# A change to a kernel

A Trainium2 kernel in raw Bass. Each change is traced through the code before it is run; then its result is given, and at the end why.

## The inputs

The reference program's inputs, by name, type and shape:

~~~text
x: float32 [3125, 32]
src: int32 [100000]
dst: int32 [100000]
edge_attr_4: float32 [100000, 4]
L0_gnn_W1: float32 [64, 64]
L0_gnn_b1: float32 [64]
L0_gnn_W2: float32 [64, 128]
L0_gnn_b2: float32 [128]
L0_gnn_W3: float32 [128, 64]
L0_gnn_b3: float32 [64]
L0_gnn_W4: float32 [64, 32]
L0_gnn_b4: float32 [32]
L2_gnn_weight: float32 [32, 32]
L2_gnn_bias: float32 [32]
L3_gnn_Wl1: float32 [32, 256]
L3_gnn_Wr1: float32 [32, 256]
L3_gnn_att1: float32 [8, 32]
L3_gnn_b1: float32 [32]
L3_gnn_g1: float32 [32]
L3_gnn_be1: float32 [32]
L3_gnn_Wl2: float32 [32, 256]
L3_gnn_Wr2: float32 [32, 256]
L3_gnn_att2: float32 [8, 32]
L3_gnn_b2: float32 [32]
L3_gnn_g2: float32 [32]
L3_gnn_be2: float32 [32]
L3_gnn_Wl3: float32 [32, 256]
L3_gnn_Wr3: float32 [32, 256]
L3_gnn_att3: float32 [8, 32]
L3_gnn_b3: float32 [32]
L3_gnn_g3: float32 [32]
L3_gnn_be3: float32 [32]
~~~

## The kernel

This version passes the check below. Parts that the changes do not touch are left out, as marked.

~~~python
from contextlib import ExitStack
import numpy as np
import concourse.bass as bass
from concourse import mybir
ALU = mybir.AluOpType
ACT = mybir.ActivationFunctionType
AX = mybir.AxisListType
F32 = mybir.dt.float32
BF16 = mybir.dt.bfloat16
I32 = mybir.dt.int32
F16 = mybir.dt.float16
P = 128
# ... lines 13 to 32 left out
CHUNKS = SLOTS // CHUNK
# ... lines 34 to 36 left out
SPAN = 512
HALF_W = 13
FOLD = SPAN // P
GROUPS = -(-W // FOLD)
DENSE = [g for g in range(G) if 6 * g % 13 >= 7]
PLAIN = [g for g in range(G) if 6 * g % 13 < 7]
LEAD = 24
ND, NP, NS = len(DENSE), len(PLAIN), 4 * len(DENSE)
# ... lines 45 to 58 left out
def build(nc, x, edge_blocks, L0, W_gcn, b_gcn, gat, out):
    with ExitStack() as ctx:
        def sb(name, shape, dt=F32):
            return ctx.enter_context(nc.sbuf_tensor(name, shape, dt))
        def sem(name):
            return ctx.enter_context(nc.semaphore(name))
        ps = ctx.enter_context(nc.psum_tensor("ps", [P, 8, 512], F32))
# ... lines 66 to 91 left out
        lanes = sb("lanes", [P, FOLD])
# ... lines 93 to 97 left out
        ones = sb("ones", [P, P])
# ... lines 99 to 128 left out
        first_hot = sb("first_hot", [P, CHUNKS])
        first_old = sb("first_old", [P, CHUNKS])
        lane = sb("lane", [P, 1])
# ... lines 132 to 182 left out
        bt0 = [o0[:, 1424 + 2048 * k:1424 + 2048 * (k + 1)].bitcast(BF16).rearrange("p (k n e) -> p k n e", k=FOLD, n=8)
# ... lines 184 to 188 left out
        rline = [o0[:, 512 * k:512 * (k + 1)].bitcast(F16) for k in range(2)]
        bt = [o0[:, 1024 + 2048 * k:1024 + 2048 * (k + 1)].bitcast(BF16).rearrange("p (k e) -> p k e", k=FOLD)
# ... lines 191 to 205 left out
        bt1 = [o0[:, 2560 + 1024 * k:2560 + 1024 * (k + 1)].bitcast(BF16).rearrange("p (k n e) -> p k n e", k=FOLD, n=4)
# ... lines 207 to 227 left out
        weights_in, weights_zeroed = sem("weights_in"), sem("weights_zeroed")
        edges_in = sem("edges_in")
        wins_read = sem("wins_read")
        dst_floated, signs_summed = sem("dst_floated"), sem("signs_summed")
        wins_spread, wins_summed = sem("wins_spread"), sem("wins_summed")
        lasts_found, lasts_spread = sem("lasts_found"), sem("lasts_spread")
        consts_made = sem("consts_made")
        weights_made = sem("weights_made")
        counts_made = sem("counts_made")
        counts_summed = sem("counts_summed")
        steps_made = sem("steps_made")
        blocks_in = sem("blocks_in")
        blocks_floated = sem("blocks_floated")
        slots_turned = sem("slots_turned")
        slots_copied = sem("slots_copied")
        flags_spread = sem("flags_spread")
        flags_turned = sem("flags_turned")
        flags_copied = sem("flags_copied")
        table_ready = sem("table_ready")
        table_stored = sem("table_stored")
        idx_made = sem("idx_made")
        gathered = [sem(f"gathered{b}") for b in range(3)]
        rows_in3 = [sem(f"rows_in3_{b}") for b in range(3)]
        x0_stored, x0_in = sem("x0_stored"), sem("x0_in")
        hot_made = sem("hot_made")
        d_in = [sem(f"d_in{b}") for b in range(2)]
        r0_in = [sem(f"r0_in{b}") for b in range(2)]
        bt0_made, one0_read, one0_picked, one0_kept = sem("bt0_made"), sem("one0_read"), sem("one0_picked"), sem("one0_kept")
        x0_made, tab0_kept = sem("x0_made"), sem("tab0_kept")
        hot_stored = [sem(f"hot_stored{b}") for b in range(2)]
# ... lines 258 to 264 stand in the diff
        heads_made, tails_turned = sem("heads_made"), sem("tails_turned")
        carry_made, cols_turned = sem("carry_made"), sem("cols_turned")
        d_made, lasts_made, e_made = sem("d_made"), sem("lasts_made"), sem("e_made")
        weight_made, fall_made, fdiag_made = sem("weight_made"), sem("fall_made"), sem("fdiag_made")
        weight_turned, lasts_turned, endmax_copied = sem("weight_turned"), sem("lasts_turned"), sem("endmax_copied")
        fall_spread = sem("fall_spread")
# ... lines 271 to 277 stand in the diff
        h2_summed, h2_made = sem("h2_summed"), sem("h2_made")
        h3_summed, h3_made = sem("h3_summed"), sem("h3_made")
        agg_summed = sem("agg_summed")
        acc_added = sem("acc_added")
        src_abs, src_hot, grp_hot = sem("src_abs"), sem("src_hot"), sem("grp_hot")
        degree_step, degree_summed = sem("degree_step"), sem("degree_summed")
        r_made, r_stored = sem("r_made"), sem("r_stored")
        r1_in = [sem(f"r1_in{b}") for b in range(2)]
        bt1_made, one_read, one_picked, one_kept = sem("bt1_made"), sem("one_read"), sem("one_picked"), sem("one_kept")
        tab_kept = sem("tab_kept")
        r_in = [sem(f"r_in{b}") for b in range(2)]
        dhot_in = [sem(f"dhot_in{b}") for b in range(2)]
        rows_in4 = [sem(f"rows_in{q}") for q in range(4)]
        bt_made, dense_read, picked_made = sem("bt_made"), sem("dense_read"), sem("picked_made")
        found_made = sem("found_made")
        dense_summed, dense_added = sem("dense_summed"), sem("dense_added")
        plain_hot, plain_summed, plain_added = sem("plain_hot"), sem("plain_summed"), sem("plain_added")
        z_summed = sem("z_summed")
        px_made = sem("px_made")
        root_asked, root_done = sem("root_asked"), sem("root_done")
        small_asked, small_turned, small_copied = sem("small_asked"), sem("small_turned"), sem("small_copied")
        small_summed = sem("small_summed")
        zn_summed, zn_read = sem("zn_summed"), sem("zn_read")
        y_asked, y_folded, y_turned, y_copied, y_summed = sem("y_asked"), sem("y_folded"), sem("y_turned"), sem("y_copied"), sem("y_summed")
        bn_asked, bn_summed = sem("bn_asked"), sem("bn_summed")
        xq_turned, xq_made, squared = sem("xq_turned"), sem("xq_made"), sem("squared")
        scaled, norm_turned, x_given, tab_copied = sem("scaled"), sem("norm_turned"), sem("x_given"), sem("tab_copied")
        h3_biased, linked = sem("h3_biased"), sem("linked")
        out_stored = sem("out_stored")
        block = ctx.enter_context(nc.Block())
# ... lines 308 to 336 left out
        def pool_convolution(pool, pas):
            if pas == 1:
# ... lines 339 to 342 left out
            pool.wait_ge(table_stored, 16 * (pas + 1))
            for p_, g in enumerate(PLAIN):
                at = (pas - 1) * NP + p_
                if at >= 4:
                    pool.wait_ge(plain_summed, at - 3)
                for j in range(8):
                    read = (8 * p_ + j - LEAD) * NS // (8 * NP)
                    if read > 0:
                        pool.wait_ge(dense_read, (pas - 1) * NS + read)
# ... lines 352 to 355 left out
        def _(pool):
            pool.iota(iota[:, :], [[1, P]], 0, 0, allow_small_or_imprecise_dtypes=True).then_inc(consts_made, 1)
            pool.memset(ones[:, :], 1.0).then_inc(consts_made, 1)
            pool.wait_ge(consts_made, 2)
            pool.affine_select(ident[:, :], ones[:, :], [[-1, P]], ALU.is_equal, 0.0, 0, 1).then_inc(consts_made, 1)
# ... lines 361 to 363 left out
            pool.iota(lane[:, :], [[0, 1]], 0, 1, allow_small_or_imprecise_dtypes=True).then_inc(consts_made, 1)
# ... lines 365 to 384 left out
        def sp_pass0(sp):
# ... lines 386 to 395 left out
            def sources_for(c):
                if c >= CHUNKS:
                    return
                if c >= 2:
                    sp.wait_ge(bt0_made, FOLD * (c - 1))
# ... lines 401 to 431 left out
        def sp_attention(sp, l):
# ... lines 433 to 438 left out
                for half in range(2):
                    at = 512 * (n % 2)
                    sp.dma_start(turned[:, b, 512 * half:512 * (half + 1)],
                                 turned_dram[8 * c + 4 * half + n // 2, :, at:at + 512]).then_inc(halves_in[b], 16)
            def hot_for(k):
                b, c, n = k % 2, k // 8, piece_of(k)
                if k >= 2:
                    sp.wait_ge(att_summed, 4 * (l * G + k - 1))
                for half in range(2):
                    at = 512 * (n % 2)
                    sp.dma_start(hot[:, b, 4 * half:4 * half + 4, :].rearrange("p j n -> p (j n)"),
                                 hot_dram[8 * c + 4 * half + n // 2, :, at:at + 512]).then_inc(hot_in[b], 16)
            def numbers_for(c):
                if c >= CHUNKS:
                    return
                at = l * CHUNKS + c
                if at >= 2:
                    sp.wait_ge(bt1_made, FOLD * (at - 1))
                first = CHUNK * c + CHUNK // 2 + 4 * PIECE + PIECE - 1
                sp.dma_start(rline1[at % 2].rearrange("p (n e) -> p n e", n=4),
                             r_dram.rearrange("a (f e) -> (a f) e", f=2)[first:first + 13:4, :].partition_broadcast(P)
                             ).then_inc(r1_in[at % 2], 16)
            numbers_for(0)
            rows_for(0)
            rows_for(1)
            numbers_for(1)
            for u in range(G + LAG):
                if u % 8 == 5:
                    numbers_for(u // 8 + 2)
                if u + 2 < G:
# ... lines 469 to 480 stand in the diff
            sp.wait_ge(table_stored, 16 * (pas + 1))
            for d, g in enumerate(DENSE):
                at = (pas - 1) * ND + d
                b = at % 2
                if d >= 2:
                    numbers_of(sp, pas, d)
                if at >= 2:
                    sp.wait_ge(dense_summed, 4 * (at - 1))
                sp.dma_start(dhot[b].rearrange("p j n -> p (j n)"), hot_dram[g, :, :]).then_inc(dhot_in[b], 16)
        def store_table(sp, n):
            sp.wait_ge(table_ready, n + 1)
            sp.wait_ge(tab_copied, n)
            sp.dma_start(table.rearrange("(w p) c -> p w c", p=P), tab[:, :, :]).then_inc(table_stored, 16)
        weights = [
            (w1[0:C, 0:HID], L0[0][C:2 * C, :]), (w1[2 * C:3 * C, HID:P], L0[0][C:2 * C, :]),
            (w1[C:2 * C, 0:HID], L0[0][0:C, :]), (w1[3 * C:4 * C, HID:P], L0[0][0:C, :]),
            (w1less[C:2 * C, :], L0[0][C:2 * C, :]), (w1less[3 * C:4 * C, :], L0[0][C:2 * C, :]),
            (w2[0:HID, 0, :], L0[2]), (w2[HID:P, 1, :], L0[2]), (w3[:, :], L0[4]), (w4[0:HID, :], L0[6]), (w4[HID:P, :], L0[6]),
            (bcol[0:HID, 0:1], L0[1].rearrange("(p a) -> p a", a=1)),
            (bcol[HID:P, 0:1], L0[1].rearrange("(p a) -> p a", a=1)),
            (bcol[:, 1:2], L0[3].rearrange("(p a) -> p a", a=1)),
            (b3row[:, :], L0[5].partition_broadcast(P)), (b4row[:, :], L0[7].partition_broadcast(P)),
            *[(wg[q * C:(q + 1) * C, :], W_gcn) for q in range(4)], (bgrow[:, :], b_gcn.partition_broadcast(P)),
        ]
        for l, (Wl, Wr, att, bias, gamma, beta) in enumerate(gat):
            flat = att.rearrange("h c -> (h c)")
            weights += [(wcat[l][k * C:(k + 1) * C, k // 2, 0:HC], (Wl, Wr)[k % 2]) for k in range(4)]
            weights += [(attblk[l][hh * C:(hh + 1) * C, t, 3 * H + 4 * t + hh:3 * H + 4 * t + hh + 1],
                         att[4 * t + hh, :].rearrange("(p a) -> p a", a=1))
                        for t in range(2) for hh in range(4)]
            weights += [(wsum[l][q * C:(q + 1) * C, 0:HC], (Wr, Wl)[q % 2]) for q in range(4)]
            weights += [(attrow[l][:, :], flat.partition_broadcast(P))]
            weights += [(chan[l][q * C:(q + 1) * C, k:k + 1], v.rearrange("(p a) -> p a", a=1))
                        for q in range(4) for k, v in enumerate((bias, gamma, beta))]
            weights += [(brow[l][:, k, :], v.partition_broadcast(P)) for k, v in enumerate((bias, gamma, beta))]
# ... lines 516 to 518 left out
        def _(sp):
# ... lines 520 to 552 left out
            sp.wait_ge(bt1_made, FOLD * CHUNKS * LAYERS)
# ... lines 554 to 558 left out
        def act_pass0(act):
            for s in range(G + 1):
                if s > 0:
                    act.wait_ge(h1_summed, s)
                    act.activation(h1, ps[:, 4, :], ACT.Relu, bias=bcol[:, 0:1]).then_inc(h1_made, 1)
                    act.wait_ge(h2_summed, s)
                    act.activation(h2, ps[:, 5:7, :].rearrange("p k c -> p (k c)"), ACT.Relu, bias=bcol[:, 1:2]
# ... lines 566 to 569 left out
        def act_attention(act, l):
# ... lines 571 to 577 left out
            def leaky(g, t):
# ... lines 579 to 581 left out
                for side in range(2):
                    act.activation(rz[g % 2][:, 2 * t + side, :], ps[:, Z + side, :], ACT.Relu).then_inc(rz_made, 1)
# ... lines 584 to 596 left out
                    act.wait_ge(l_summed, 4 * (l * G + 8 * done + 8))
                    act.activation(lg, ps[:, LG, :], ACT.Copy).then_inc(lg_copied, 1)
                if phase == 2 and 0 <= done < CHUNKS:
                    act.wait_ge(lasts_turned, l * CHUNKS + done + 1)
                    act.activation(endmax, ps[:, MISC, :], ACT.Copy).then_inc(endmax_copied, 1)
                    act.wait_ge(endmax_copied, l * CHUNKS + done + 1)
                    weights_of(8 * done)
                if u < G:
                    leaky(u, 0)
                k = u + 1 - LAG
                if 0 <= k < G and k % 8 != 0:
                    weights_of(k)
                if u < G:
                    leaky(u, 1)
                if phase == 1 and 0 <= done < CHUNKS:
                    act.wait_ge(d_made, l * CHUNKS + done + 1)
                    act.activation(weight, weight, ACT.Exp).then_inc(weight_made, 1)
                    act.wait_ge(e_made, l * CHUNKS + done + 1)
                    act.activation(fall[:, :], fall[:, :], ACT.Exp).then_inc(fall_made, 1)
                if u + 1 < G:
                    keep(u + 1)
                    turn(u + 1)
        def act_degree(act):
            for g in range(G):
                b = g % 2
                if g >= 2:
                    act.wait_ge(degree_step, g - 1)
                for j in range(8):
                    last_ = act.activation(srchot[:, b, j, 0:P], iota[:, :], ACT.Abs, bias=src_b[:, 8 * g + j:8 * g + j + 1])
                last_.then_inc(src_abs, 1)
# ... lines 627 to 632 stand in the diff
                act.activation(nodeT[0:rows_, k:k + c], ps[0:rows_, k // 512, k % 512:k % 512 + c], ACT.Copy
                               ).then_inc(small_copied, 1)
        def act_table(act, n):
            act.wait_ge(x_given, n)
            act.activation(tab[:, :, 0:C], (T1[:, :, :] if n < 3 else X[:, :, :]), ACT.Copy).then_inc(tab_copied, 1)
        def act_root(act, n):
            act.wait_ge(root_asked, n + 1)
            act.activation(root[:, 0:powers[n].shape[1]], powers[n], ACT.Sqrt).then_inc(root_done, 1)
        @block.scalar
        def _(act):
            act.wait_ge(dst_floated, 1)
            for w in range(HALF_W, W):
                if w > HALF_W:
                    act.wait_ge(signs_summed, w - HALF_W)
                act.activation(signs, dst_all, ACT.Sign, bias=win[:, 11, w:w + 1], accum_out=win[:, 12, w:w + 1]
                               ).then_inc(signs_summed, 1)
            act.wait_ge(weights_zeroed, 2 + 3 * LAYERS)
            for dst, srcw in weights[0::2]:
                act.dma_start(dst, srcw).then_inc(weights_in, 16)
            act.wait_ge(r_made, 1)
            for g in range(4):
                ns = min(P, STEPS - P * g)
                act.wait_ge(slots_turned, 4 + g + 1)
                for r, to in enumerate((prevf, nextf)):
                    for hf in range(2):
                        k = 2 * r + hf
                        act.activation(to.rearrange("p (s f) -> p s f", f=2)[:, P * g:P * g + ns, hf],
                                       ps[:, 2 * g + 1, k * P:k * P + ns], ACT.Copy).then_inc(slots_copied, 1)
            act.wait_ge(lasts_found, 1)
            for q in range(PIECE):
                act.activation(spreads[1].rearrange("p (c q) r h -> p c q r h", c=CHUNKS)[:, :, q, :, :],
                               last.rearrange("p (c r q) -> p c q r", c=CHUNKS, r=PIECES)[:, :, q, :].unsqueeze(3).broadcast_to(
                                   [P, CHUNKS, PIECES, H]), ACT.Copy, scale=-BIG).then_inc(lasts_spread, 1)
            for n in range(2 * Q // 4):
                act.wait_ge(flags_turned, n + 1)
                tile = (newF, newR)[n // (Q // 4)]
                k = n % (Q // 4)
                act.activation(tile[:, 4 * k:4 * k + 4, :].rearrange("p g e -> p (g e)"), ps[:, n % 8, :], ACT.Copy
                               ).then_inc(flags_copied, 1)
            act_pass0(act)
            act_small(act, 0)
            for n in range(2):
# ... lines 675 to 683 stand in the diff
            act.wait_ge(xq_turned, 1)
            for to, of in ((XQ[:, 0:512], ps[:, 2, :]), (XQ[:, 512:768], ps[:, 3, 0:256]), (XQ[0:C, 768:896], ps[0:C, 3, 256:384])):
                act.activation(to, of, ACT.Copy).then_inc(xq_made, 1)
            for l in range(LAYERS):
                if l > 0:
                    act_table(act, 3 + l)
                act_attention(act, l)
                act.wait_ge(exp_asked, l + 1)
                act.activation(selfcol[:, 0:2, :, :], selfcol[:, 0:2, :, :], ACT.Exp).then_inc(exp_done, 1)
                for n in range(YT):
                    c = min(4, 2 * W - 4 * n) * P
                    act.wait_ge(y_turned, l * YT + n + 1)
                    act.activation(yT[:, 512 * n:512 * n + c], ps[:, 1 + n % 6, 0:c], ACT.Copy).then_inc(y_copied, 1)
                act.wait_ge(scaled, 2 * l + 1)
                for k, (p_, a, b) in enumerate(((P, 0, 768), (C, 768, 768 + LAST))):
                    act.activation(YJ[0:p_, a:b], YC[0:p_, a:b], ACT.Square, bias=bn[0:p_, 0, 0:1],
                                   accum_out=bn[0:p_, 2, k:k + 1]).then_inc(squared, 1)
                act_root(act, 5 + l)
                if l < LAYERS - 1:
                    act.wait_ge(scaled, 2 * l + 2)
                    for p_, a, b in ((P, 0, 768), (C, 768, 896)):
                        act.activation(XQ[0:p_, a:b], YC[0:p_, a:b], ACT.Identity, bias=chan[l][0:p_, 2:3]).then_inc(xq_made, 1)
            act_root(act, 5 + LAYERS)
        def pe_pass0(pe):
            def read_one(g):
                c, n = g // 8, g % 8
                pe.wait_ge(bt0_made, FOLD * (c + 1))
                if g > 0:
                    pe.wait_ge(one0_picked, g)
                for k in range(FOLD):
                    cols = len(range(k, W, FOLD)) * C
                    for s in range(3):
                        mm = pe.matmul(ps[:, 1, 0:cols], bt0[c % 2][:, k, n, :], tab0[:, k::FOLD, s * C:(s + 1) * C],
                                       start=(k == 0 and s == 0), stop=(k == FOLD - 1 and s == 2), skip_group_check=True)
# ... lines 718 to 753 left out
                    at = j * P
                    mm = pe.matmul(ps[:, 7, j * HID:(j + 1) * HID], h2[:, at:at + P], w3[:, :], start=True, stop=True)
                mm.then_inc(h3_summed, 1)
            def sums(g):
                pe.wait_ge(h3_made, g + 1)
                pe.wait_ge(hot_made, g + 1)
                pe.wait_ge(acc_added, 4 * g)
                for j in range(8):
                    k = j // 2
                    mm = pe.matmul(ps[:, 2, k * (HID + 1):(k + 1) * (HID + 1)], hot[:, g % 2, j, :], h3[:, j, :],
                                   start=(j % 2 == 0), stop=(j % 2 == 1))
                mm.then_inc(agg_summed, 1)
            pe.wait_ge(tab0_kept, 1)
            read_one(0)
            read_one(1)
            for s in range(G + 2):
                if 0 <= s - 1 < G:
                    first_layer(s - 1)
                if s + 2 < G:
                    read_one(s + 2)
                if 0 <= s - 1 < G:
                    second_layer(s - 1)
                if s >= 2:
                    sums(s - 2)
                if s < G:
                    rows_in(s)
                if 0 <= s - 1 < G:
                    third_layer(s - 1)
        def pe_convolution(pe, pas):
            base, dbase = (pas - 1) * NP, (pas - 1) * ND
# ... lines 784 to 790 stand in the diff
                    at = (2 * (i % 4) + j) * P
                    for k in range(FOLD):
                        n = len(range(k, W, FOLD)) * C
                        for s in range(3):
                            mm = pe.matmul(ps[:, GB + i % 2, 224 * j:224 * j + n], bt[b][:, k, at:at + P],
                                           tabparts[:, k::FOLD, (2 + s) * C:(3 + s) * C],
                                           start=(k == 0 and s == 0), stop=(k == FOLD - 1 and s == 2),
                                           skip_group_check=True)
                mm.then_inc(dense_read, 1)
            def sum_dense(i):
                d = dbase + i // 4
                b = d % 2
                pe.wait_ge(dhot_in[b], 16 * (d // 2 + 1))
                pe.wait_ge(found_made, 4 * dbase + i + 1)
                if 4 * dbase + i > 1:
                    pe.wait_ge(dense_added, 4 * dbase + i - 1)
                for j in range(2):
                    at = 2 * (i % 4) + j
                    mm = pe.matmul(ps[:, DB[i % 2], 0:C], dhot[b][:, at, :], found32[:, b, at, :], start=(j == 0),
                                   stop=(j == 1))
                mm.then_inc(dense_summed, 1)
            def sum_plain(p_):
                at = base + p_
                pe.wait_ge(plain_hot, at + 1)
                pe.wait_ge(rows_in4[at % 4], 128 * (at // 4 + 1))
                if at >= 2:
                    pe.wait_ge(plain_added, 4 * (at - 1))
                for j in range(8):
                    k = j // 2
                    mm = pe.matmul(ps[:, at % 2, k * 3 * C:(k + 1) * 3 * C], hotb[:, at % 2, j, :],
# ... lines 821 to 829 left out
            pe.wait_ge(table_ready, pas + 1)
            if pas == 1:
# ... lines 832 to 835 left out
            for n, (kind, i) in enumerate(ITEMS):
# ... lines 837 to 842 left out
                while pas == 1 and counted < G and counted * len(ITEMS) < (n + 1) * G:
# ... lines 844 to 846 left out
            if pas == 1:
                pe.matmul(ps[:, DEG, 0:W], zeros[:, 0:P], zeros[:, 0:W], start=False, stop=True,
                          skip_group_check=True).then_inc(degree_summed, 1)
        def pe_attention(pe, l):
# ... lines 851 to 902 left out
            def read_one(g):
                c, m = g // 8, g % 8 // 2
                at = l * CHUNKS + c
                pe.wait_ge(bt1_made, FOLD * (at + 1))
                if l * G + g > 1:
                    pe.wait_ge(one_picked, (l * G + g) // 2)
                for k in range(FOLD):
                    cols = len(range(k, W, FOLD)) * C
                    for s in range(3):
                        mm = pe.matmul(ps[:, AG, 272:272 + cols], bt1[at % 2][:, k, m, :],
                                       tabC[:, k::FOLD, s * C:(s + 1) * C], start=(k == 0 and s == 0),
                                       stop=(k == FOLD - 1 and s == 2), skip_group_check=True)
# ... lines 915 to 942 left out
            for u in range(G + LAG):
# ... lines 944 to 963 left out
                if phase == 2 and ends and done > 0:
                    pe.wait_ge(fdiag_made, at + 1)
                    pe.wait_ge(endmax_copied, at + 1)
                    pe.matmul(ps[:, MISC, 0:H], ones[0:H, :], fdiag[:, :], start=True, stop=True).then_inc(fall_spread, 1)
# ... lines 968 to 1062 left out
        def _(pe):
            pe.wait_ge(consts_made, 6)
            pe.wait_ge(counts_made, 1)
            pe.matmul(ps[:, 0, 0:W - 1], ones[:, :], win[:, 0, 1:W], start=True, stop=True).then_inc(counts_summed, 1)
            pe.wait_ge(wins_spread, 4)
            pe.matmul(ps[:, 1, :], ones[:, :], spread_win, start=True, stop=True).then_inc(wins_summed, 1)
# ... lines 1069 to 1094 left out
            pe.matmul(ps[:, 2, 0:2 * CHUNKS], ones[0:1, :], firsts[:, :, :].rearrange("p a b -> p (a b)"),
                      start=True, stop=True).then_inc(firsts_spread, 1)
# ... lines 1097 to 1112 left out
        def _(v):
# ... lines 1114 to 1120 left out
            def ts(o, a, s1, s2, op0, op1=ALU.bypass):
                link(v.tensor_scalar(o, a, s1, s2, op0, op1))
            def stt(o, a, s_, b, op0, op1):
                link(v.scalar_tensor_tensor(o, a, s_, b, op0, op1))
            def cp(o, a):
                link(v.tensor_copy(o, a))
            asked = [0]
            def rsqrt():
# ... lines 1129 to 1136 left out
                ts(t_, t_, -0.5, 1.5, ALU.mult, ALU.add)
                tt(x_, r_, t_, ALU.mult)
            def layernorm(of):
                mean, var = nodecol[:, 1, :], nodecol[:, 2, :]
                link(v.tensor_reduce(mean, of, AX.X, ALU.add))
                ts(mean, mean, 1.0 / C, None, ALU.mult)
# ... lines 1143 to 1145 left out
                ts(var, var, 1.0 / C, EPS, ALU.mult, ALU.add)
                rsqrt()
                tt(X[:, :, :], T2[:, :, :], wide(var, C), ALU.mult)
            def give_table(of, first=False):
                hi, mid, lo = (tabparts[:, :, (2 + k) * C:(3 + k) * C] for k in range(3))
                if first:
                    cp(tab[:, :, 0:C], of)
                else:
                    v.sem_inc(x_given, 1)
                cp(hi, of)
                tt(T2[:, :, :], of, hi, ALU.subtract)
                cp(mid, T2[:, :, :])
# ... lines 1158 to 1170 left out
            ts(win[:, 11, 0:W], iota[:, 0:W], -float(P), 0.5, ALU.mult, ALU.add)
            cp(dst_all, dst_i)
# ... lines 1173 to 1176 left out
            ts(win[:, 0, HALF_W:W], win[:, 12, HALF_W:W], -0.5, 512.0, ALU.mult, ALU.add)
# ... lines 1178 to 1183 left out
            cp(before[:, 1:W], ps[:, 0, 0:W - 1])
            cp(win_i[:, 0, :], before)
            ts(win_i[:, 0, :], win_i[:, 0, :], 8, None, ALU.arith_shift_right)
            cp(blk0, win_i[:, 0, :])
            ts(win_i[:, 1, :], before, float(BLOCK - 1), None, ALU.add)
            ts(win_i[:, 1, :], win_i[:, 1, :], 8, None, ALU.arith_shift_right)
            cp(blk1, win_i[:, 1, :])
# ... lines 1191 to 1194 left out
            link(v.tensor_tensor_scan(ends[:, 0:W], ones[:, 0:W], steps[:, 0:W], 0.0, ALU.mult, ALU.add))
            link(v.memset(starts[:, 0:1], 0.0))
            cp(starts[:, 1:W + 1], ends[:, 0:W])
# ... lines 1198 to 1204 left out
            ts(blk4, blk4, float(BLOCKS - 1), 0.0, ALU.min, ALU.max)
            cp(block_no[:, :], blk4)
# ... lines 1207 to 1210 left out
            ts(below[:, :], win4, -float(P), None, ALU.mult)
# ... lines 1212 to 1216 left out
            for k in range(FOLD):
                ts(lanes[:, k:k + 1], lane[:, 0:1], float(P * k), None, ALU.add)
            cp(identb[:, :], ident[:, :])
            ts(step_tmp, step_win, float(W - 1), None, ALU.min)
# ... lines 1221 to 1225 left out
            cp(packed[:, :], code)
            v.wait_ge(blocks_in, 64)
            for g in range(4):
                cp(blocks_f[:, g, :], blocks_i[:, g, :])
            v.sem_inc(blocks_floated, 1)
            for g in range(4):
                ts(r_int, blocks_i[:, g, 0:BLOCK], SPAN - 1, None, ALU.bitwise_and)
                cp(r_half[:, g, :], r_int)
            for g in range(4):
                ts(d_half[:, g, :], blocks_f[:, g, BLOCK:2 * BLOCK], below[:, g:g + 1], None, ALU.add)
            v.sem_inc(r_made, 1)
            for r, to in enumerate((src, dstf)):
                for g in range(4):
                    ns = min(P, STEPS - P * g)
                    v.wait_ge(slots_turned, g + 1)
                    for hf in range(2):
                        k = r * 2 + hf
                        cp(to.rearrange("p (s f) -> p s f", f=2)[:, P * g:P * g + ns, hf], ps[:, 2 * g, k * P:k * P + ns])
                if r == 0:
                    cp(idx[:, :], src)
# ... lines 1246 to 1252 left out
            for q in range(PIECE):
                ts(to[:, :, q, :, :], of[:, :, q, :].unsqueeze(3).broadcast_to([P, CHUNKS, PIECES, H]), -BIG, None, ALU.mult)
# ... lines 1255 to 1257 left out
            ts(sltmp, dloc[:, :], 0.0, None, ALU.is_ge)
            stt(valid, dloc[:, :], float(P - 1), sltmp, ALU.is_le, ALU.mult)
            ts(gone, valid, 1.0, BIG, ALU.subtract, ALU.mult)
            slint = sltmp.bitcast(I32)
            cp(slint, src)
            ts(slint, slint, 9, None, ALU.arith_shift_right)
            cp(valid, slint)
            tt(spanhot0, wide(valid.rearrange("p (g j) -> p g j", j=8)[:, :, 7], GROUPS), down(iota[:, 0:GROUPS], G), ALU.is_equal)
# ... lines 1266 to 1275 left out
            cp(ps[:, 3, 0:P], iota[:, :])
            link(v.memset(acc[:, :, 0:HID + 1], 0.0))
            def pairs_code():
                pairs = step_tmp[0:1, 0:STEPS].rearrange("p (c a b m k) -> p a k b c m", c=CHUNKS, a=2, b=2, m=4)
                codes = win[0:1, 0:4, :].rearrange("p a b -> p (a b)")[:, 0:G].rearrange("p (c m b) -> p b c m", m=4, b=2)
                for b in range(2):
# ... lines 1282 to 1285 left out
                    cp(packed2[:, :].rearrange("p (c m b) -> p b c m", m=4, b=2)[:, b, :, :], code)
            def turned0(g):
# ... lines 1288 to 1292 left out
                v.tensor_scalar(turned[:, b, :], dline[b], lanes[:, 0:1], None, ALU.is_equal).then_inc(turned_made, 1)
            def hot0(g):
# ... lines 1295 to 1300 left out
                v.tensor_tensor(hot[:, b, :, :], wide(dloc[:, 8 * g:8 * g + 8], P), down(ps[:, 3, 0:P], 8),
                                ALU.is_equal).then_inc(hot_made, 1)
            def stationary0(c, k):
# ... lines 1304 to 1307 left out
                v.tensor_scalar(bt0[c % 2][:, k, :, :].rearrange("p n e -> p (n e)"), rline0[c % 2], lanes[:, k:k + 1],
                                None, ALU.is_equal).then_inc(bt0_made, 1)
# ... lines 1310 to 1339 left out
            def prepare0(n):
# ... lines 1341 to 1343 left out
                if n == 1:
                    cp(slint, src)
                    ts(slint, slint, 7, None, ALU.arith_shift_right)
                    cp(src_a, slint)
# ... lines 1348 to 1350 left out
                if n == 3:
                    cp(slint, src)
                    ts(slint, slint, 9, None, ALU.arith_shift_right)
                    cp(grp, slint)
                if 4 <= n < 4 + CHUNKS:
                    c = n - 4
                    ones_of = grp.rearrange("p (c a b m j) -> p c a b m j", c=CHUNKS, a=2, b=2, m=4)[:, :, 1, 1, :, PIECE - 1]
                    tt(spanhot[:, 4 * c:4 * c + 4, :], wide(ones_of[:, c, :], GROUPS), down(iota[:, 0:GROUPS], 4), ALU.is_equal)
                if n == 17:
                    ts(lastmask[:, :], lastmask[:, :], float(LAST), None, ALU.is_lt)
                if 18 <= n < 22:
                    q = n - 18
                    at = slice(q * C, (q + 1) * C)
                    cp(alike[at, :].rearrange("p (k c) -> p k c", k=4), down(ident[at, at], 4))
                if 22 <= n < 22 + LAYERS:
                    at = attblk[n - 22][:, :, 3 * H:4 * H]
                    ts(at, at, 0.8, None, ALU.mult)
                if 26 <= n < 26 + 4 * LAYERS:
# ... lines 1369 to 1371 left out
                    if part == 1:
                        for k in range(2):
                            link(v.tensor_reduce(wcat[l][:, k, HC:ZC], tmp2[:, k, :].rearrange("p (h c) -> p h c", h=H),
                                                 AX.X, ALU.add))
                            cp(linblk[l][64 * k:64 * k + 64, 3 * H:4 * H], wcat[l][64 * k:64 * k + 64, k, HC:ZC])
# ... lines 1377 to 1379 left out
                    if part == 3:
                        stt(tmp, wsum[l][:, 0:HC], 0.2, attrow[l][:, :], ALU.mult, ALU.mult)
                        link(v.tensor_reduce(wsum[l][:, HC:ZC], tmp.rearrange("p (h c) -> p h c", h=H), AX.X, ALU.add))
                        ts(attrow[l][:, :], attrow[l][:, :], 0.8, None, ALU.mult)
# ... lines 1384 to 1388 left out
                if n == 54:
                    cp(firsts[:, 0, :], dloc[0:1, :].rearrange("p (c s) -> p c s", c=CHUNKS)[:, :, 0])
                    ts(firsts[:, 1, :], newF[0:1, :, :].rearrange("p (c q) e -> p c (q e)", c=CHUNKS)[:, :, 0], -1.0, None,
# ... lines 1392 to 1397 left out
            for k in range(FOLD):
# ... lines 1399 to 1417 left out
            cp(count, acc[:, :, HID])
            v.sem_inc(small_asked, 1)
            ts(most, count, 1.0, None, ALU.max)
            link(v.reciprocal(inv, most))
            cp(rs, most)
            ts(empty[:, :], count, 0.0, -BIG, ALU.is_equal, ALU.mult)
            tt(T1[:, :, :], wide(count, C), down(b4row[:, :], W), ALU.mult)
            tt(T1[:, :, :], T1[:, :, :], wide(inv, C), ALU.mult)
            tt(T1[:, :, :], T1[:, :, :], X[:, :, :], ALU.add)
            rsqrt()
            ts(dis, count, 0.0, None, ALU.is_gt)
            tt(dis, dis, rs, ALU.mult)
            summed = acc[:, :, GROUPS * C:(GROUPS + 1) * C]
            def gcn(pas):
                base, dbase = (pas - 1) * NP, (pas - 1) * ND
                order = [(acc_zeroed, pas)]
                def found(g):
                    code = v.value_load(packed[0:1, g:g + 1], min_val=0, max_val=(1 << 20) - 1)
                    return [window_of(v, code, k) for k in range(4)]
                def add(w, cols, of, made, count):
                    at = acc[:, bass.ds(w, 1), 0:cols].rearrange("p a c -> p (a c)")
                    v.wait_ge(*order[0])
                    v.tensor_tensor(at, at, of, ALU.add).then_inc(made, 1)
                    order[0] = (made, count)
                def stationary(d, k):
                    if d >= dbase + ND:
                        return
                    b = d % 2
                    if k == 0:
                        v.wait_ge(r_in[b], 16 * (d // 2 + 1))
                        if d >= 2:
                            v.wait_ge(dense_read, 4 * (d - 1))
                            v.wait_ge(picked_made, 4 * (d - 1))
# ... lines 1451 to 1457 stand in the diff
                    v.tensor_tensor(picked[d % 2][:, at:at + 2, :, :],
                                    ps[:, GB + i % 2, 0:2 * GROUPS * C].rearrange("p (j g c) -> p j g c", j=2, g=GROUPS),
                                    gmask[:, d % 2, at:at + 2, :].unsqueeze(3).broadcast_to([P, 2, GROUPS, C]), ALU.mult
                                    ).then_inc(picked_made, 1)
                    v.wait_ge(picked_made, 4 * dbase + i + 1)
                    if d >= 2:
                        v.wait_ge(dense_summed, 4 * (d - 1))
                    v.tensor_reduce(found32[:, d % 2, at:at + 2, :], picked[d % 2][:, at:at + 2, :, :].rearrange(
                        "p j g c -> p j c g"), AX.X, ALU.add).then_inc(found_made, 1)
                windows = {}
                def add_dense(i):
                    if i % 4 == 0:
                        windows["dense"] = found(DENSE[i // 4])
                    v.wait_ge(dense_summed, 4 * dbase + i + 1)
                    add(windows["dense"][i % 4], C, ps[:, DB[i % 2], 0:C], dense_added, 4 * dbase + i + 1)
                def plain_one_hot(p_):
                    if p_ >= NP:
                        return
                    at, g = base + p_, PLAIN[p_]
                    v.tensor_tensor(hotb[:, at % 2, :, :], wide(dloc[:, 8 * g:8 * g + 8], P), down(ps[:, IOTA, 0:P], 8),
                                    ALU.is_equal).then_inc(plain_hot, 1)
                def add_plain(p_):
                    at = base + p_
                    ws = found(PLAIN[p_])
                    v.wait_ge(plain_summed, at + 1)
                    for k, w in enumerate(ws):
                        add(w, 3 * C, ps[:, at % 2, k * 3 * C:(k + 1) * 3 * C], plain_added, 4 * at + k + 1)
                def degree_groups(g):
                    if g >= 2:
                        v.wait_ge(degree_step, g - 1)
                    v.tensor_tensor(srchot[:, g % 2, :, P:P + W], wide(src_a[:, 8 * g:8 * g + 8], W),
                                    down(ps[:, IOTA, 0:W], 8), ALU.is_equal).then_inc(grp_hot, 1)
                def begin():
                    if pas == 1:
                        cp(ps[:, IOTA, 0:P], iota[:, :])
                        degree_groups(0)
                        degree_groups(1)
                    for k in range(FOLD):
                        stationary(dbase, k)
                    plain_one_hot(0)
                def run():
                    counted = 2
                    for n, (kind, i) in enumerate(ITEMS):
                        if kind == "dense":
                            stationary(dbase + i // 4 + 1, i % 4)
                            pick(i)
                            if i > 0:
                                add_dense(i - 1)
                        else:
                            plain_one_hot(i + 1)
                            add_plain(i)
                        while pas == 1 and counted < G and (counted - 2) * len(ITEMS) < (n + 1) * G:
                            degree_groups(counted)
                            counted += 1
                    add_dense(NS - 1)
                    v.wait_ge(*order[0])
                    link(v.tensor_reduce(summed, acc[:, :, 0:3 * C].rearrange("p w (k c) -> p w c k", k=3), AX.X, ALU.add))
                return begin, run
            begin, run = gcn(1)
            begin()
            v.wait_ge(small_summed, 1)
            for w, o in out_parts(2):
                tt(T2[:, w, :].rearrange("p (i q) c -> p i q c", q=o.shape[2]), o,
                   inv[:, w].rearrange("p (i q) -> p i q", q=o.shape[2]).unsqueeze(3).broadcast_to(o.shape), ALU.mult)
            tt(T1[:, :, :], T1[:, :, :], T2[:, :, :], ALU.add)
            for b in range(2):
                v.wait_ge(hot_stored[b], 16 * HALF)
            layernorm(T1[:, :, :])
            tt(T1[:, :, :], X[:, :, :], wide(dis, C), ALU.mult)
            give_table(T1[:, :, :])
            run()
            tt(T1[:, :, :], summed, wide(dis, C), ALU.mult)
            tt(T1[:, :, :], T1[:, :, :], X[:, :, :], ALU.add)
            layernorm(T1[:, :, :])
            v.wait_ge(degree_summed, 1)
            ts(out_rs, ps[:, 7, 0:W], 1.0, None, ALU.max)
            rsqrt()
            tt(T1[:, :, :], X[:, :, :], wide(out_rs, C), ALU.mult)
            give_table(T1[:, :, :])
            begin, run = gcn(2)
            v.wait_ge(firsts_spread, 1)
            ts(first_hot[:, :], ps[:, 2, 0:CHUNKS], lane[:, 0:1], None, ALU.is_equal)
            cp(first_old[:, :], ps[:, 2, CHUNKS:2 * CHUNKS])
            begin()
            run()
            tt(T1[:, :, :], summed, wide(rs, C), ALU.mult)
            v.sem_inc(small_asked, 1)
            v.wait_ge(small_summed, 2)
            for w, o in out_parts(4):
                tt(T2[:, w, :].rearrange("p (i q) c -> p i q c", q=o.shape[2]), o,
                   bgrow[:, :].unsqueeze(1).unsqueeze(1).broadcast_to(o.shape), ALU.add)
            stt(T1[:, :, :], T2[:, :, :], 0.0, X[:, :, :], ALU.max, ALU.add)
            layernorm(T1[:, :, :])
            def stationary_one(l, c, k):
                at = l * CHUNKS + c
                if k == 0:
                    v.wait_ge(r1_in[at % 2], 16 * (at // 2 + 1))
                    if at >= 2:
                        v.wait_ge(one_read, 4 * (at - 1))
                v.tensor_scalar(bt1[at % 2][:, k, :, :].rearrange("p n e -> p (n e)"), rline1[at % 2], lanes[:, k:k + 1],
                                None, ALU.is_equal).then_inc(bt1_made, 1)
            def pick_one(l, g):
                at = (l * G + g) // 2
                v.wait_ge(one_read, at + 1)
                if at > 0:
                    v.wait_ge(one_kept, at)
                v.tensor_tensor(cand, ps[:, AG, 272:272 + GROUPS * C].rearrange("p (g c) -> p g c", g=GROUPS),
                                wide(spanhot[:, g // 2, :], C), ALU.mult).then_inc(one_picked, 1)
                v.wait_ge(one_picked, at + 1)
                v.tensor_reduce(xs[:, (g // 8) % 2, g % 8, 7, 0:C], cand.rearrange("p g c -> p c g"), AX.X, ALU.add
                                ).then_inc(one_kept, 1)
            def attention(l):
                def found(k):
                    code = v.value_load(packed2[0:1, k:k + 1], min_val=0, max_val=(1 << 20) - 1)
                    return [window_of(v, code, i) for i in range(4)]
                def weigh(k, side):
# ... lines 1574 to 1613 left out
                def exchange(c):
# ... lines 1615 to 1617 left out
                    cp(ahead[:, :, :, 1:PIECES + 1], got[:, 0, :, :, :])
                    cp(behind[:, :, :, 0:PIECES], got[:, 1, :, :, :])
# ... lines 1620 to 1625 left out
                    cp(rows_[:, 0, :, :], state[:, 0, :, 0:PIECES])
                    cp(rows_[:, 1, :, :], state[:, 1, :, 1:PIECES + 1])
                    if c < CHUNKS - 1:
                        cp(ahead[:, 0, :, 0:1], state[:, 0, :, PIECES:PIECES + 1])
# ... lines 1630 to 1632 left out
                def settle(c):
                    at = l * CHUNKS + c
                    v.wait_ge(cols_turned, 2 * at + 2)
                    cp(carrycol[:, :], ps[:, MISC, 0:2])
# ... lines 1637 to 1643 left out
                    v.tensor_scalar(fall[:, :], fall[:, :], 0.0, first_old[0:H, c:c + 1], ALU.min, ALU.mult).then_inc(e_made, 1)
                for u in range(8, G + LAG):
# ... lines 1646 to 1649 left out
                    if phase == 2 and ends and c > 0:
                        v.wait_ge(fall_spread, l * (CHUNKS - 1) + c)
                        ts(fscale[:, :], ps[:, MISC, 0:H], first_hot[:, c:c + 1], 1.0, ALU.mult, ALU.add)
# ... lines 1653 to 1706 left out
            for l in range(LAYERS):
                give_table(X[:, :, :])
                v.tensor_copy(tabC, tabparts[:, :, 2 * C:5 * C]).then_inc(tab_kept, 1)
                for k in range(FOLD):
# ... lines 1711 to 1760 left out
                for k, (p_, a, b) in enumerate(sizes):
# ... lines 1762 to 1765 left out
                    if l < LAYERS - 1:
                        ts(to, of, chan[l][0:p_, 0:1], None, ALU.add)
# ... lines 1768 to 1774 left out
                ts(bn[:, 0, 0:1], ps[:, 1, 0:1], -1.0 / N, None, ALU.mult)
# ... lines 1776 to 1781 left out
                ts(bn[:, 1, 0:1], ps[:, 2, 0:1], 1.0 / N, EPS, ALU.mult, ALU.add)
                rsqrt()
                tt(bn[:, 1, 0:1], bn[:, 1, 0:1], chan[l][:, 1:2], ALU.mult)
                for p_, a, b in ((P, 0, 768), (C, 768, 768 + LAST)):
                    ts(YC[0:p_, a:b], YC[0:p_, a:b], bn[0:p_, 0, 0:1], bn[0:p_, 1, 0:1], ALU.add, ALU.mult)
# ... lines 1787 to 1824 left out
~~~

## The check

Each version is built for the chip and then run in the instruction-level simulator with its race detector on. The run must end, and the outputs must be finite and agree with the reference within bounds. A version can fail by a data race, a semaphore race, a deadlock, NaN or inf, wrong values, a read of memory that it has not written, or a refusal by the build. The simulator fills memory that was never written with NaN and refuses most reads of bytes that still belong to an earlier tile.

## Change 1, to the kernel above

~~~diff
--- before.py
+++ after.py
@@ -258,7 +258,7 @@
         hot_in = [sem(f"hot_in{q}") for q in range(2)]
         firsts_made, firsts_spread = sem("firsts_made"), sem("firsts_spread")
         acc_zeroed = sem("acc_zeroed")
-        att_spread = sem("att_spread")
+        bt_apart, bt2_made = sem("bt_apart"), sem("bt2_made")
         halves_in = [sem(f"halves_in{b}") for b in range(2)]
         x_made, xt_ready, xs_kept = sem("x_made"), sem("xt_ready"), sem("xs_kept")
         rz_made, l_summed, lg_copied = sem("rz_made"), sem("l_summed"), sem("lg_copied")
@@ -271,7 +271,6 @@
         pm_made, att_summed, att_added = sem("pm_made"), sem("att_summed"), sem("att_added")
         turned_made = sem("turned_made")
         turned_stored = [sem(f"turned_stored{b}") for b in range(2)]
-        turned_in = [sem(f"turned_in{b}") for b in range(2)]
         xwin_in = [sem(f"xwin_in{b}") for b in range(2)]
         xT_copied = sem("xT_copied")
         h1_summed, h1_made = sem("h1_summed"), sem("h1_made")
@@ -469,12 +468,14 @@
                     rows_for(u + 2)
                 if 0 <= u + 2 - LAG < G:
                     hot_for(u + 2 - LAG)
+        def stationary_there(d):
+            return (bt_made, FOLD * (d + 1)) if d < ND else (bt2_made, FOLD * (d - ND + 1))
         def numbers_of(sp, pas, d):
             at, g = (pas - 1) * ND + d, DENSE[d]
             if at == 0:
                 sp.wait_ge(one0_read, G)
             if at >= 2:
-                sp.wait_ge(bt_made, FOLD * (at - 1))
+                sp.wait_ge(*stationary_there(at - 2))
             sp.dma_start(rline[at % 2], r_dram[4 * g:4 * g + 4, :].rearrange("a r -> (a r)").partition_broadcast(P)
                          ).then_inc(r_in[at % 2], 16)
         def sp_convolution(sp, pas):
@@ -627,6 +628,14 @@
                 act.wait_ge(src_abs, g + 1)
                 act.activation(srchot[:, b, :, 0:P], srchot[:, b, :, 0:P], ACT.Relu, bias=ones[:, 0:1], scale=-1.0
                                ).then_inc(src_hot, 1)
+        def act_stationary(act, d):
+            b, at = d % 2, d - ND
+            act.wait_ge(r_in[b], 16 * (d // 2 + 1))
+            act.wait_ge(dense_read, 4 * (d - 1))
+            for k in range(FOLD):
+                act.activation(bt[b][:, k, :], rline[b], ACT.Abs, bias=lanes[:, k:k + 1], scale=-1.0).then_inc(bt_apart, 1)
+            act.wait_ge(bt_apart, FOLD * (at + 1))
+            act.activation(bt[b], bt[b], ACT.Relu, bias=ones[:, 0:1], scale=-1.0).then_inc(bt2_made, FOLD)
         def act_small(act, n):
             act.wait_ge(small_turned, n + 1)
             for rows_, k, c in SMALL_COPIES[n]:
@@ -675,9 +684,13 @@
                 act_root(act, n)
             act_table(act, 1)
             act_degree(act)
+            for d in range(ND, ND + 2):
+                act_stationary(act, d)
             for n in range(2, 4):
                 act_root(act, n)
             act_table(act, 2)
+            for d in range(ND + 2, 2 * ND):
+                act_stationary(act, d)
             act_small(act, 1)
             act_root(act, 4)
             act_table(act, 3)
@@ -784,7 +797,7 @@
             def read(i):
                 d = dbase + i // 4
                 b = d % 2
-                pe.wait_ge(bt_made, FOLD * (d + 1))
+                pe.wait_ge(*stationary_there(d))
                 if 4 * dbase + i > 1:
                     pe.wait_ge(picked_made, 4 * dbase + i - 1)
                 for j in range(2):
@@ -1451,7 +1464,8 @@
                         g = DENSE[d - dbase]
                         link(v.tensor_tensor(gmask[:, b, :, :], wide(grp[:, 8 * g:8 * g + 8], GROUPS),
                                              down(iota[:, 0:GROUPS], 8), ALU.is_equal))
-                    v.tensor_scalar(bt[b][:, k, :], rline[b], lanes[:, k:k + 1], None, ALU.is_equal).then_inc(bt_made, 1)
+                    if pas == 1:
+                        v.tensor_scalar(bt[b][:, k, :], rline[b], lanes[:, k:k + 1], None, ALU.is_equal).then_inc(bt_made, 1)
                 def pick(i):
                     d, at = dbase + i // 4, 2 * (i % 4)
                     v.wait_ge(dense_read, 4 * dbase + i + 1)
~~~

### Trace

1. Hunks in order.
 - Semaphores: `att_spread` goes; `bt_apart` and `bt2_made` come.
 - `turned_in` (two semaphores) goes.
 - SP: new `stationary_there(d)`; `numbers_of` waits on it for `at - 2` before refilling `rline[at % 2]`.
 - ACT: new `act_stationary`, four Abs and one Relu into `bt[b]`, reading `rline[b]`, `lanes`, `ones`.
 - ACT body: two calls after `act_degree`, the rest after `act_table(act, 2)`.
 - PE `read` waits on `stationary_there(d)`.
 - DVE `stationary` writes `bt` only when `pas == 1`.

2. Is the arithmetic a one-hot? An activation computes func(scale*in + bias). The first step gives |lane + 128k - r|, with r an integer from `bitwise_and` with SPAN - 1, so 0..511, exact in fp16. Written to bf16, 0 stays 0, 1 stays 1, and anything from 2 to 511 rounds to at least 2. The second gives relu(1 - a): 1 for a = 0, otherwise 0. That equals `is_equal` for all k in 0..3. r = 511 at k = 0, lane 127: 384, then 0. r = 511 at k = 3, lane 127: 0, then 1. The values agree.

3. Shapes and operands. `rline[k]` is 512 fp32 columns seen as 1024 fp16. `bt[b]` is 2048 fp32 columns seen as 4096 bf16, split into 4 x 1024, so each `bt[b][:, k, :]` takes exactly one `rline`. All are SBUF, the biases are [P,1] fp32, and no engine or PSUM write-dtype rule is touched. Abs and Relu with scale -1 and pointer bias are legal ACTIVATE forms. Bytes do not grow.

4. Who writes `lanes` and `ones` before ACT reads? `lanes` is written by `ts(lanes[:, k:k + 1], ...)` through `link`, ahead of `v.sem_inc(r_made, 1)`; ACT has passed `act.wait_ge(r_made, 1)` long before. How `link` waits is left out, but ACT has since waited on `x_given`. `ones` comes from Pool with `consts_made`; DVE and PE waits on that stand before signals that ACT has since waited for, and `act_degree` already reads `ones[:, 0:1]`.

5. ACT in-place hazard. Per d the four Abs raise `bt_apart` by 4. For d = ND, at = 0, the wait is 4; d = ND+1 waits 8; d = 2ND-1 waits 4*ND. Only Abs instructions raise it, each batch after the previous batch's wait. The Relu therefore reads completed data, and its own increment is attached to the engine instruction.

6. Does the count of `bt2_made` fit? Relu adds FOLD = 4 at once. PE asks for 4*(d-ND+1): d = ND gives 4, d = ND+1 gives 8, last gives 4*ND. For pass 1, `bt_made` reaches 4*ND: `stationary` returns at d >= dbase + ND, so d = 0..ND-1 give 4 each. PE's last pass-1 wait is 4*ND, reachable. One question stays on the increment by 4: the Trainium skill's overview says compute semaphores go by 1, stated against the DMA's 16, and other text says only "can". No printed compute instruction uses a larger increment, so some doubt remains about the builder.

7. Reuse of `bt[b]`. ACT waits `dense_read >= 4*(d-1)`. At d = ND that is 4*(ND-1): all reads of 0..ND-2, the last user of this slot being ND-2. At d = ND+1 it is 4*ND, covering ND-1. At d = ND+2 it is 4*(ND+1), all reads of ND. PE's reads themselves waited on the writer (DVE or Relu), so write-after-write is ordered transitively too.

8. Reuse of `rline`. At at = ND the DMA waits on `bt_made` 4*(ND-1); at at = ND+1 on 4*ND; at at = ND+2 on `bt2_made` 4; at at = ND+3 on 8. Each names the last reader of that slot, and the Relu follows all four Abs reads by the `bt_apart` wait. At at < ND nothing alters.

9. `r_in[b]` now has two waiters, ACT and DVE; DVE still waits although it no longer reads. Could a later DMA's increments meet either wait early? The DMA for d+2 is issued only after `bt2_made` for d, which follows ACT's seeing the full 16*(d//2+1). So the value is already complete when the next starts, and a late DVE `wait_ge` is met by settled increments alone. Nothing mixed can satisfy it.

10. Deadlock at the pass boundary. ACT sits in `act_stationary(ND)` and `(ND+1)` before roots 2 and 3, which the layernorm after `run()` and the `out_rs` root need. Needed are `dense_read` 4*ND and r_in for ND and ND+1. Pass-1 PE reads need `picked_made`, `bt_made` and the degree hots, which ACT finished in `act_degree`; no root is needed inside `run()`. `r_in` needs `numbers_of(sp, 2, 0)` and `(2, 1)`, called in left-out SP lines: `sp_convolution` itself only calls from d >= 2. If they stood behind `store_table(sp, 2)`, which waits on `tab_copied` 2, there would be a cycle; printed lines do not show that, and their being split from the loop behind `wait_ge(table_stored, ...)` suggests prefetch ahead of the table.

11. Later trips. For d >= ND+2 ACT has passed `act_table(act, 2)`, so table 3 can be stored and SP enters its loop. SP at d needs `dense_summed` 4*(at-1), i.e. sums of d-2, before numbers for d+1; PE can reach these with stationaries up to d-1 done. `act_small(act, 1)` and root 4 serve `small_asked` 2 and the layernorm, both after `run()` of pass 2. Loop closes at 2ND-1 without a cycle.

12. Early writing. ACT writes both `bt` slots while DVE ends pass 1 or is in the inter-pass layernorm. `bt[0]` lived through the same layernorm and `give_table` between `begin()` and `run()` in pass 1, so those buffers do not share it. For `bt[1]`, at o0 3072..5120, the placement of T2 and scratch is left out; no printed alias overlaps in that interval.

13. DVE in pass 2 keeps `gmask` with its `picked_made` wait; `pick` is unaffected by the missing `bt` write. Attention's `bt1` writes follow pass 2's last `dense_read` through the picks, so ACT and PE use is over.

14. Removed names: `att_spread` and `turned_in` appear in no printed line; `halves_in` serves the turned loads. The left-out lines cannot be judged.

15. Weighing: every printed ordering closes. Riskiest is ACT's early write of `bt` at the pass boundary, closed by `act.wait_ge(dense_read, 4 * (d - 1))`. Residual risk is a cycle with hidden SP order, a hidden alias of `bt[1]`, or the increment by FOLD. The forecast is a pass.

Verdict before the run: it passes the check (chance of passing: 77 in 100).

### Result

The version failed with a data race.

~~~text
PsumBankConflict: PSUM bank conflict (core 0): PE WRITE(ps) and the earlier DVE READ(ps) both use PSUM bank 2, partitions 0-31, and nothing orders them: the earlier instruction is DVE instruction #2579 and engine PE is only synchronized with DVE instructions through #2578.
Prior Instruction I-116436 : DVE TensorScalarPtr wait:S[firsts_spread]>=1 out=[dt.float32@first_hot_set:[[13, 128], [1, 13]]] in=[dt.float32@ps_set+1024:[[4096, 128], [1, 13]], dt.float32@lane_set:[[1, 128], [1, 1]]] op0=AluOpType.is_equal reverse0=False op1=AluOpType.bypass reverse1=False apply_transpose=False is_tensor_scalar_addr=False is_scalar_tensor_tensor=False is_tensor_tensor_scan=False negate_second_output=False  update:S[linked]++1
Current Instruction I-67846 :  PE Matmult wait:S[picked_made]>=191 out=[dt.float32@ps_set+1024:[[4096, 128], [1, 224]]] in=[dt.bfloat16@hot_set+64:[[4096, 128], [640, 7], [1, 32]], dt.bfloat16@region0_set+2048:[[13312, 128], [1, 128]]] start_tensor_calc=True stop_tensor_calc=False tile_size=(128, 128) tile_position=(0, 0) 
~~~

## Trying a fix

The DVE instruction #2579 is the `first_hot` comparison, which reads `ps[:, 2, 0:CHUNKS]` just before `begin()` of pass 2. The PE matmul writes 224 columns of bank 2, `ps[:, GB + i % 2, ...]`. Its wait on `picked_made` for 191 is `4 * dbase + i - 1` with i = 0 and dbase = ND = 48, a pick of pass 1. Formerly `bt_made` for 4 * 49 came from `begin()`, after this read. The change of PE's wait in `read` to `stationary_there(d)` takes `bt2_made` from ACT, which may run ahead, so PE stands ordered only through #2578. The `first_old` copy reads bank 2 too and is exposed likewise. A repair must give PE a DVE count from `begin()`. `plain_one_hot(0)` raises `plain_hot` to base + 1 there. Moving the two reads ahead of `give_table` would lean on left-out PE lines.

~~~diff
--- before.py
+++ after.py
@@ -799,4 +799,6 @@
                 b = d % 2
                 pe.wait_ge(*stationary_there(d))
+                if i == 0:
+                    pe.wait_ge(plain_hot, base + 1)
                 if 4 * dbase + i > 1:
                     pe.wait_ge(picked_made, 4 * dbase + i - 1)
~~~

`plain_hot` at base + 1 follows both bank 2 reads in DVE order, so every dense read of pass 2 comes after them. `begin()` waits for no read of its own pass, so no cycle is added, and later increments of `plain_hot` follow the counted ones on the same engine. ACT still builds the stationaries. What remains is a second fault behind this one: a hidden alias of `bt[1]` with scratch that DVE uses between the passes, or hidden SP order. Chance of passing: 80 in 100.

The patched version passed the check.

The run confirms that the race is gone and shows no other; it is a simulator result, since the patched version was not run on a chip. The patch cures the fault. "A repair must give PE a DVE count from `begin()`" is too strong: any DVE increment raised by `cp(first_old[:, :], ...)` or after it would do, if neither it nor anything ahead of it in DVE order waits for a dense read of pass 2. In pass 2, `plain_hot` also holds PE for `gmask` and the first plain one-hot. In pass 1 it adds no hold, because `begin()` stands before the `give_table` whose `table_ready` PE has already awaited. That the read with i = 0 comes before the other dense reads rests on left-out lines, in which PE calls `read`.

## Why change 1 failed

The rule is that two engines on one PSUM bank and quadrant must be ordered, whatever columns they touch. It comes from the message and from the Trainium skill's PSUM page. Before the change, PE's wait on the stationaries that `begin()` built gave that order. `pe.wait_ge(table_ready, pas + 1)` does not, because `give_table` stands ahead of the two reads.

A chip would likely be harmed (not run). That page says that such a meeting raises `PSUM_COLLISION` and spoils reads. The matmul's columns 0 to 223 also overwrite the columns still to be read.

The trace in hindsight. No step asked what else PE's wait on `bt_made` had ordered. Step 13 turned to the DVE in pass 2 but named only `gmask`, `pick` and attention's `bt1` writes. It never looked at what stands just before `begin()`. Steps 7 and 8 tested only `bt` and `rline`, as if the old semaphore guarded nothing but those buffers. Step 15's "every printed ordering closes" was therefore false. Step 12's "no printed alias overlaps in that interval" does not hold for the columns 3072..5120 as such: both `bt0` and both `bt1` views overlap them, though pass 0 and the attention use those views, not the work between the passes.

The printed code showed the place: two DVE reads of `ps[:, 2, ...]` between `give_table` and `begin()`, while PE's pass 2 starts on `table_ready`. The convolution uses `at % 2` for banks 0 and 1 and bank 7 for the degrees. The value of `GB` is left out, so bank 2 was a suspect to test.

Step 6's doubt about an increment of 4, step 10's about a hidden cycle and step 12's about an alias are not faults in this check: the patched version keeps all three and passes.

To carry over. When a producer moves to another engine and its consumer's wait moves with it, list every earlier access that the old wait also ordered and that conflicts with what the consumer touches, PSUM accesses by bank and quadrant included. For each, check that another wait still gives the order, or add one.
